# A change to a kernel

A Trainium2 kernel in raw Bass. Each change is traced through the code before it is run; then its result is given, and at the end why.

## The inputs

The reference program's inputs, by name, type and shape:

~~~text
L0_attn_hidden_states: float32 [4, 512, 128]
L0_attn_Wq: float32 [128, 128]
L0_attn_bq: float32 [128]
L0_attn_Wk: float32 [128, 128]
L0_attn_bk: float32 [128]
L0_attn_Wv: float32 [128, 128]
L0_attn_bv: float32 [128]
L0_attn_Wo: float32 [128, 128]
L0_attn_bo: float32 [128]
L0_attn_Weq: float32 [128, 128]
L0_attn_beq: float32 [128]
L0_attn_Wek: float32 [128, 128]
L0_attn_bek: float32 [128]
L0_attn_amp_w: float32 [16, 128]
L0_attn_amp_b: float32 [16]
L0_attn_ph_w: float32 [16, 128]
L0_attn_ph_b: float32 [16]
L0_attn_mix_w: float32 [16, 8, 8]
L0_attn_mix_b: float32 [16, 8]
L0_attn_ln_g: float32 [128]
L0_attn_ln_b: float32 [128]
L0_ffn_kernel: bfloat16 [128, 128]
L0_ffn_input_scale: float32 [1]
L0_ffn_kernel_scale: float32 [1]
L0_ffn_bias: bfloat16 [128]
~~~

## The kernel

This version passes the check below.

~~~python
import concourse.bass as bass
from concourse import mybir
from contextlib import ExitStack
import math
fp32 = mybir.dt.float32
bf16 = mybir.dt.bfloat16
u32 = mybir.dt.uint32
ALU = mybir.AluOpType
ACT = mybir.ActivationFunctionType
B, S, D, H = 4, 512, 128, 16
HD = D // H
P = 128
NT = S // P
GH = 4
NG = H // GH
CH = 8
R = 2 * HD
TERMS = 6
KR = TERMS * R
MP = 3
SUP, DECAY, ENT, EPS = 0.3, 0.1, 0.5, 1e-5
SCALE = 1.0 / math.sqrt(HD)
NEG = -3.0e38
GROUPS = ((0, 3), (3 * R, 2), (5 * R, 1))
def attention_block(nc, hs, hsT, wqk, bqk, fac_q, fac_k, wv, wv_nat, mixbd, bv_col, mixb, wap, bap,
                    bv_row, wo, bo, ln_g, ln_b, kern, s_in, s_k, fbias, ident, diagfix, kmask,
                    scratch, out):
    ctx = ExitStack()
    with ctx:
        def sb(name, shape, dt=fp32):
            return ctx.enter_context(nc.sbuf_tensor(name, shape, dt))
        def pb(name):
            return ctx.enter_context(nc.psum_tensor(name, [P, 512], fp32))
        def sem(name):
            return ctx.enter_context(nc.semaphore(name))
        hsT_sb = sb("hsT_sb", [P, B * S])
        hs_sb = sb("hs_sb", [P, B * NT, D])
        wqk_sb = sb("wqk_sb", [P, 4, P])
        bqk_sb = sb("bqk_sb", [P, 4])
        fac_sb = [sb("facq_sb", [P, 2, S]), sb("fack_sb", [P, 2, S])]
        bvc_sb = sb("bvc_sb", [P, 1])
        wap_sb = sb("wap_sb", [P, 2 * H])
        bap_sb = sb("bap_sb", [P, 2 * H])
        wo_sb = sb("wo_sb", [P, D])
        bo_sb = sb("bo_sb", [P, D])
        g_sb = sb("g_sb", [P, D])
        b_sb = sb("b_sb", [P, D])
        kern_sb = sb("kern_sb", [P, D], bf16)
        kq_sb = sb("kq_sb", [P, D], bf16)
        sc_sb = sb("sc_sb", [P, 2])
        rs_sb = sb("rs_sb", [P, 2])
        ss_sb = sb("ss_sb", [P, 1])
        fb_sb = sb("fb_sb", [P, D], bf16)
        id_sb = sb("id_sb", [P, P])
        idb_sb = sb("idb_sb", [P, P], bf16)
        fix_sb = sb("fix_sb", [P, P])
        km_sb = sb("km_sb", [P, 2])
        neghalf = sb("neghalf", [P, NT])
        halfpi = sb("halfpi", [P, 1])
        proj = sb("proj", [P, S])
        faced = sb("faced", [P, 2, S])
        parts = sb("parts", [P, 2, 3, S], bf16)
        Qst = sb("Qst", [P, NG, 2, GH, S], bf16)
        Kst = sb("Kst", [P, NG, 2, GH, S], bf16)
        Kd = sb("Kd", [P, 2, 2, S], bf16)
        fixed_all = sb("fixed", [P, NT * (S + P)])
        R_all = sb("R_sb", [P, 2, NT * (S + P)])
        Rm = sb("Rm", [P, 2, GH, NT, P])
        mx = sb("mx", [P, 2, GH * NT])
        mneg = sb("mneg", [P, GH * NT])
        mparts = sb("mparts", [P, P], bf16)
        mrows = sb("mrows", [MP * GH * NT, P], bf16)
        PT = sb("PT", [P, 2, GH, S])
        V = sb("V", [P, B * NT, H, HD])
        Vst = sb("Vst", [P, 2, NT, GH, 32])
        CT = sb("CT", [P, 2, S])
        by_tile = lambda x: x[:, 0:NT * S].rearrange("p (t n) -> p t n", t=NT)
        on_diagonal = lambda x: x[:, :].rearrange("p (t n) -> p t n", t=NT)[:, :, 0:P]
        fixed, fixed_diag = by_tile(fixed_all), on_diagonal(fixed_all)
        scored = [by_tile(R_all[:, i, :]) for i in range(2)]
        scored_diag = [on_diagonal(R_all[:, i, :]) for i in range(2)]
        mpart = lambda i: mparts[:, i * GH * NT:(i + 1) * GH * NT]
        R_flat = R_all[:, :, :].rearrange("p a b -> p (a b)")
        faced_early = R_flat[:, 0:2 * S].rearrange("p (f n) -> p f n", f=2)
        parts_early = [R_flat[:, (2 + 3 * i) * S:(5 + 3 * i) * S].bitcast(bf16).rearrange("p (f a n) -> p f a n", f=2, a=3)
                       for i in range(2)]
        early = PT[:, :, :, :].rearrange("p a b c -> p (a b c)")
        at = [0]
        def lent(n):
            at[0] += n
            return early[:, at[0] - n:at[0]]
        wv_sb = lent(2 * D)
        wvn_sb, mix_sb, bvb_sb = lent(D), lent(D), lent(P)
        bvv_sb = lent(2 * D)
        ap_sb = lent(B * NT * 2 * H).rearrange("p (i n) -> p i n", n=2 * H)
        co_sb = lent(4 * B * NT * H).rearrange("p (k n) -> p k n", k=4)
        VS = [x.rearrange("p (i n) -> p i n", n=2 * D) for x in
              (Qst[:, NG - 1, :, :, :].rearrange("p f j n -> p (f j n)").bitcast(fp32),
               Rm[:, 1, :, :, :].rearrange("p j t n -> p (j t n)"))]
        HALF = B * NT // 2
        rden = sb("rden", [P, NT, GH])
        cn = sb("cn", [P, NT, D])
        hs_bo = sb("hs_bo", [P, NT, D])
        hs_b = sb("hs_b", [P, NT, D])
        x1 = sb("x1", [P, NT, D])
        x2 = sb("x2", [P, NT, D])
        st = sb("st", [P, NT, 6])
        mv = sb("mv", [P, NT, 2])
        ve = sb("ve", [P, NT])
        rstd = sb("rstd", [P, NT])
        q1 = sb("q1", [P, NT, D])
        q2 = sb("q2", [P, NT, D])
        cnT = q2[:, :, :].rearrange("p t n -> p (t n)")
        xb = sb("xb", [P, NT, D], bf16)
        xq = sb("xq", [P, NT, D], bf16)
        xqT = sb("xqT", [P, S], bf16)
        SB = [pb(f"SB{i}") for i in range(3)]
        EB = pb("EB")
        ST = [pb("ST0"), pb("ST1")]
        CB = pb("CB")
        MB = pb("MB")
        VP = [CB, SB[2]]
        MBh = MB[:, :].bitcast(bf16)
        in_first = sem("in_first")
        in_rest = sem("in_rest")
        in_late = sem("in_late")
        ones_set = sem("ones_set")
        early_ready = sem("early_ready")
        early_split = sem("early_split")
        early_stored = sem("early_stored")
        const_set = sem("const_set")
        proj_ready = sem("proj_ready")
        proj_copied = sem("proj_copied")
        faced_ready = sem("faced_ready")
        hi_ready = sem("hi_ready")
        left_ready = sem("left_ready")
        mid_ready = sem("mid_ready")
        parts_ready = sem("parts_ready")
        parts_stored = sem("parts_stored")
        stacks_in = [sem(f"stacks_in{i}") for i in range(NG)]
        kd_ready = sem("kd_ready")
        e_ready = sem("e_ready")
        fixed_ready = sem("fixed_ready")
        s_ready = sem("s_ready")
        r_ready = sem("r_ready")
        rm_ready = sem("rm_ready")
        msplit = sem("msplit")
        mt_ready = sem("mt_ready")
        mt_copied = sem("mt_copied")
        mrows_in = sem("mrows_in")
        st_ready = sem("st_ready")
        exp_ready = sem("exp_ready")
        v_ready = sem("v_ready")
        pv_ready = sem("pv_ready")
        ct_copied = sem("ct_copied")
        vp_ready = sem("vp_ready")
        vp_copied = sem("vp_copied")
        vprep = sem("vprep")
        vact = sem("vact")
        v_mixed = sem("v_mixed")
        ctx_turned = sem("ctx_turned")
        ctx_normed = sem("ctx_normed")
        kd_too = sem("kd_too")
        c_pe = sem("c_pe")
        c_dve = sem("c_dve")
        c_pool = sem("c_pool")
        c_act = sem("c_act")
        k_dve = sem("k_dve")
        out_done = sem("out_done")
        passed = sem("passed")
        PE_C, DVE_C, POOL_C, ACT_C = 4, 50, 10, 2
        LAG = 6
        MAXIMA_AT = (0, 2)
        NORMED_AT, OUTPUT_AT, QUANTIZED_AT, FFN_AT = (3, 2), (6, 1), (13, 3), (14, 1)
        def piece(b, k):
            return 4 * b + (k - 1)
        def score_bank(i):
            return SB[1 if i == 15 else i % 3]
        def turned_bank(b, c, k):
            return (ST + SB)[k % 4 if is_last(b, c) else k % 2]
        def is_last(b, c):
            return isinstance(b, int) and (b, c) == (B - 1, NG - 1)
        def hold(eng, s, value):
            if isinstance(value, int):
                if value > 0:
                    eng.wait_ge(s, value)
            else:
                eng.wait_ge(s, value)
        def hold_apart(eng, s, value):
            hold(eng, s, value)
            if not isinstance(value, int):
                eng.sem_inc(passed, 1)
        block = ctx.enter_context(nc.Block())
        NFIRST, NREST, NLATE = 5, 12, 10
        LOADS = 8
        @block.sync
        def _(sp):
            def take(s, dst, src):
                sp.dma_start(dst, src).then_inc(s, 16)
            sp.sem_inc(out_done, 16)
            take(in_first, wqk_sb[:, :, :], wqk)
            take(in_first, hsT_sb[:, 0:S], hsT[:, 0:S])
            take(in_first, bqk_sb[:, :], bqk)
            take(in_first, fac_sb[0][:, :, :], fac_q)
            take(in_first, fac_sb[1][:, :, :], fac_k)
            take(in_rest, wap_sb[:, :], wap)
            take(in_rest, hsT_sb[:, S:B * S], hsT[:, S:B * S])
            take(in_rest, wvn_sb[:, :], wv_nat)
            take(in_rest, mix_sb[:, :], mixbd)
            take(in_rest, wv_sb[:, 0:D], wv)
            take(in_rest, bvc_sb[:, :], bv_col)
            take(in_rest, bap_sb[:, :], bap.partition_broadcast(P))
            take(in_rest, bvv_sb[:, 0:D], bv_row.partition_broadcast(P))
            take(in_rest, bvv_sb[:, D:2 * D], mixb.partition_broadcast(P))
            take(in_rest, km_sb[:, :], kmask)
            take(in_rest, fix_sb[:, :], diagfix)
            take(in_rest, id_sb[:, :], ident)
            def take_late():
                take(in_late, kern_sb[:, :], kern)
                take(in_late, sc_sb[:, 0:1], s_in.partition_broadcast(P))
                take(in_late, sc_sb[:, 1:2], s_k.partition_broadcast(P))
                for h_ in range(2):
                    take(in_late, hs_sb[:, h_ * 8:h_ * 8 + 8, :], hs.rearrange("(i p) d -> p i d", p=P)[:, h_ * 8:h_ * 8 + 8, :])
                take(in_late, wo_sb[:, :], wo)
                take(in_late, bo_sb[:, :], bo.partition_broadcast(P))
                take(in_late, g_sb[:, :], ln_g.partition_broadcast(P))
                take(in_late, b_sb[:, :], ln_b.partition_broadcast(P))
                take(in_late, fb_sb[:, :], fbias.partition_broadcast(P))
            def store(what, b, k, s):
                sp.dma_start(scratch[b, k % 2, k // 2].rearrange("f p r h n -> (r h) (f p) n"),
                             what.rearrange("p f a n -> p (f a) n")).then_inc(s, 16)
            def store_parts(b, k):
                hold_apart(sp, parts_ready, piece(b, k))
                store(parts[:, :, :, :], b, k, parts_stored)
            def load_stacks(b, c):
                bb, g = (b, c) if c < NG else (b + 1, c - NG)
                hold_apart(sp, st_ready, 64 * b + 16 * (c - 3))
                if isinstance(bb, int) and bb == 0 and g < 2:
                    sp.wait_ge(early_stored, 32)
                else:
                    hold_apart(sp, parts_stored, 64 * bb + 32 * (g // 2))
                for row, n in GROUPS:
                    part = 3 - n
                    stack = lambda st_: st_[row:row + n * R, g, :, :, :].rearrange("p f j n -> p f (j n)")
                    from_ = lambda side, p0, p1: scratch[bb, side, g // 2, :, p0:p1, :, 4 * (g % 2):4 * (g % 2) + 4, :]\
                        .rearrange("f p r h n -> (p r) f (h n)")
                    sp.dma_start(stack(Kst), from_(1, 0, n)).then_inc(stacks_in[g], 16)
                    for f in range(2) if n > 1 else ():
                        one = scratch[bb, 0, g // 2, f, part, :, 4 * (g % 2):4 * (g % 2) + 4, :]\
                            .rearrange("r h n -> r (h n)").unsqueeze(0).broadcast_to([n, R, GH * S])
                        sp.dma_start(Qst[row:row + n * R, g, f, :, :].rearrange("p j n -> p (j n)"), one)\
                            .then_inc(stacks_in[g], 16)
                    if n == 1:
                        sp.dma_start(stack(Qst), from_(0, part, part + 1)).then_inc(stacks_in[g], 16)
            for k in range(2):
                sp.wait_ge(early_split, 5 * k + 5)
                store(parts_early[k], 0, k, early_stored)
            load_stacks(0, 0)
            store_parts(0, 2)
            load_stacks(0, 1)
            store_parts(0, 3)
            sp.wait_ge(const_set, 5)
            for g in range(1, NG):
                if g == NG - 1:
                    sp.wait_ge(v_mixed, 5)
                sp.dma_start(Kst[KR:KR + MP, g, :, :, :].rearrange("p f j n -> p (f j n)"),
                             Kst[KR:KR + MP, 0, :, :, :].rearrange("p f j n -> p (f j n)")).then_inc(ones_set, 16)
                if g == 1:
                    load_stacks(0, 2)
                    take_late()
            def write_out(b):
                hold_apart(sp, c_dve, DVE_C * b + DVE_C)
                sp.dma_start(out[b].rearrange("(t p) d -> p t d", p=P), x1[:, :, :]).then_inc(out_done, 16)
            def body(b, first=False, last=False):
                for c in range(NG):
                    if not last:
                        store_parts(b + 1, c)
                    if not last or c == 0:
                        load_stacks(b, c + 3)
                if not first:
                    write_out(b - 1)
            body(0, first=True)
            with sp.Fori(1, B - 1) as b:
                body(b)
            body(B - 1, last=True)
            write_out(B - 1)
            sp.wait_ge(out_done, 16 * B + 16)
        @block.tensor
        def _(pe):
            mm = nc.tensor.matmul
            def project(b, k, wait_sem, wait_value, bank=MB, done=proj_ready):
                hold(pe, wait_sem, wait_value)
                mm(bank[:, :], wqk_sb[:, k, :], hsT_sb[:, bass.ds(b * S, S)] if not isinstance(b, int)
                   else hsT_sb[:, b * S:b * S + S], start=True, stop=True).then_inc(done, 1)
            def entangled(b, c, j):
                g = c % NG
                if j == 0:
                    hold(pe, stacks_in[g], (LOADS * 16) * b + (LOADS * 16) * (1 + c // NG))
                hold(pe, kd_ready, 16 * b + (4 * c + j + 1))
                hold(pe, fixed_ready, 16 * b + (4 * c + j))
                for t in range(NT):
                    tile = slice(t * P, t * P + P)
                    e = mm(EB[:, tile], Qst[0:KR, g, 0, j, tile], Kd[0:KR, j % 2, 1, tile], start=True, stop=True)
                e.then_inc(e_ready, 1)
            def scores(b, c, j, t):
                g = c % NG
                tile = slice(t * P, t * P + P)
                i = 4 * j + t
                hold(pe, r_ready, 64 * b + (16 * c + i - (1 if i in (1, 15) else 2)))
                bank = score_bank(i)
                if t == 0:
                    hold(pe, kd_too, 16 * b + (4 * c + j + 1))
                s = mm(bank[:, tile], Qst[0:KR, g, 0, j, tile], Kd[0:KR, j % 2, 0, tile], start=True, stop=True)
                if t > 0:
                    s = mm(bank[:, 0:t * P], Qst[0:KR, g, 0, j, tile], Kst[0:KR, g, 0, j, 0:t * P],
                           start=True, stop=True)
                if t < NT - 1:
                    s = mm(bank[:, (t + 1) * P:S], Qst[0:KR, g, 1, j, tile],
                           Kst[0:KR, g, 1, j, (t + 1) * P:S], start=True, stop=True)
                s.then_inc(s_ready, 1)
            KM = KR + MP
            def scores_t(b, c, t, j):
                g = c % NG
                if t == 0 and j == 0:
                    hold(pe, mrows_in, 128 * b + 32 * (c + 1))
                    if isinstance(b, int) and b == c == 0:
                        pe.wait_ge(ones_set, 16 * (NG - 1))
                        pe.wait_ge(const_set, 5)
                    hold(pe, rm_ready, 16 * b + 4 * (c + 1))
                tile = slice(t * P, t * P + P)
                k = 4 * t + j
                if is_last(b, c) and k in (2, 3):
                    pe.wait_ge(r_ready, 16 * NG * B)
                else:
                    hold(pe, exp_ready, 64 * b + (16 * c + k - (3 if is_last(b, c) and k > 3 else 1)))
                bank = turned_bank(b, c, k)
                s = mm(bank[:, tile], Rm[:, c % 2, j, t, :], id_sb[:, :], start=True, stop=True, is_transpose=True)
                if t < NT - 1:
                    s = mm(bank[:, (t + 1) * P:S], Kst[0:KM, g, 0, j, tile], Qst[0:KM, g, 0, j, (t + 1) * P:S],
                           start=True, stop=True)
                if t > 0:
                    s = mm(bank[:, 0:t * P], Kst[0:KM, g, 1, j, tile], Qst[0:KM, g, 1, j, 0:t * P],
                           start=True, stop=True)
                s.then_inc(st_ready, 1)
            def contexts(b, c, t):
                if t == 0:
                    hold(pe, v_ready, 4 * b + (c + 1))
                    hold(pe, ct_copied, 4 * b + c)
                hold(pe, exp_ready, 64 * b + (16 * c + 4 * t + 4))
                for j in range(GH):
                    m = mm(CB[32 * j:32 * j + 32, :], Vst[:, c % 2, t, j, :], PT[:, t % 2, j, :],
                           start=(t == 0), stop=(t == NT - 1))
                m.then_inc(pv_ready, 1)
            def maxima_t(b, c, first):
                hold(pe, msplit, 16 * b + 4 * (c + 1))
                if first and c == 0:
                    hold(pe, early_split, 1)
                if not (first and c < 2):
                    hold(pe, ctx_normed, 8 * b + (2 * c - 2))
                if not first and c == 1:
                    hold(pe, c_act, ACT_C * (b - 1) + 1)
                mm(MBh[:, 0:P], mparts[:, :], idb_sb[:, :],
                   start=True, stop=True, is_transpose=True).then_inc(mt_ready, 1)
            def turn_contexts(b, c, last_product):
                hold(pe, ct_copied, 4 * b + (c + 1))
                hold(pe, c_dve, last_product)
                hold(pe, ctx_normed, 8 * b + 2 * c)
                for t in range(NT):
                    m = mm(MB[:, t * P:t * P + P], CT[:, c % 2, t * P:t * P + P], id_sb[:, :],
                           start=True, stop=True, is_transpose=True)
                m.then_inc(ctx_turned, 1)
            def ending(b, slot, i):
                n = lambda x: PE_C * b + x
                after_dve = lambda x: hold(pe, c_dve, DVE_C * b + x)
                if (slot, i) == NORMED_AT:
                    hold(pe, ctx_normed, 8 * b + 8)
                    for t in range(NT):
                        m = mm(MB[:, t * P:t * P + P], cn[:, t, :], id_sb[:, :], start=True, stop=True, is_transpose=True)
                    m.then_inc(c_pe, 1)
                if (slot, i) == OUTPUT_AT:
                    hold(pe, c_act, ACT_C * b + 1)
                    for t in range(NT):
                        m = mm(MB[:, t * P:t * P + P], cnT[:, t * P:t * P + P], wo_sb[:, :], start=True, stop=True)
                    m.then_inc(c_pe, 1)
                if (slot, i) == QUANTIZED_AT:
                    after_dve(35)
                    for t in range(NT):
                        m = mm(MBh[:, t * P:t * P + P], xq[:, t, :], idb_sb[:, :], start=True, stop=True, is_transpose=True)
                    m.then_inc(c_pe, 1)
                if (slot, i) == FFN_AT:
                    hold(pe, c_act, ACT_C * b + 2)
                    for t in range(NT):
                        m = mm(MB[:, t * P:t * P + P], xqT[:, t * P:t * P + P], kq_sb[:, :], start=True, stop=True)
                    m.then_inc(c_pe, 1)
            pe.wait_ge(in_first, 16 * NFIRST)
            for k in range(4):
                project(0, k, None, 0, (MB, EB, SB[0], SB[1])[k], early_ready if k < 2 else proj_ready)
            pe.wait_ge(in_rest, 16 * NREST)
            mm(ST[0][:, 0:D], wvn_sb[:, :], mix_sb[:, :], start=True, stop=True)
            pe.wait_ge(vprep, 1)
            mm(ST[0][:, D:2 * D], bvb_sb[:, :], mix_sb[:, :], start=True, stop=True).then_inc(vp_ready, 1)
            for i in range(B * NT):
                m = mm(ST[1][:, i * 2 * H:(i + 1) * 2 * H], hsT_sb[:, i * P:i * P + P], wap_sb[:, :],
                       start=True, stop=True)
            m.then_inc(vp_ready, 1)
            pe.wait_ge(vprep, 3)
            for i in range(B * NT // 2):
                hold(pe, vp_copied, i - 1)
                for h_ in range(2):
                    m = mm(VP[i % 2][:, h_ * 2 * D:(h_ + 1) * 2 * D],
                           hsT_sb[:, (2 * i + h_) * P:(2 * i + h_ + 1) * P], wv_sb[:, :], start=True, stop=True)
                m.then_inc(vp_ready, 1)
            pe.wait_ge(early_split, 6)
            entangled(0, 0, 0)
            pe.wait_ge(proj_copied, 2)
            for j in range(GH):
                for t in range(NT):
                    scores(0, 0, j, t)
                    if j == 0 and t == 1:
                        hold(pe, vp_copied, B * NT // 2)
                    if t == 3:
                        entangled(0, (j + 1) // GH, (j + 1) % GH)
            pe.wait_ge(vprep, 4)
            def step(b, c, t, first, last):
                for i in range(NT):
                    if not (last and c == NG - 1):
                        scores(b, c + 1, t, i)
                    n_ = 4 * (c + 1) + t + 1
                    if i == 3 and not (last and n_ >= H):
                        entangled(b, n_ // 4, n_ % 4)
                    k = 4 * t + i - LAG
                    if not (first and c == 0 and k < 0):
                        scores_t(b, c - (k < 0), k % 16 // 4, k % 4)
                    if i == 0 and not (first and c == 0 and t < 3):
                        contexts(b, c - (t < 3), (t - 3) % NT)
                    if (t, i) == MAXIMA_AT:
                        maxima_t(b, c, first)
                    if (t, i) == (1, 0) and not last:
                        project(b + 1, c, mt_copied, 4 * b + (c + 1))
                    if (t, i) == (1, 3) and not last:
                        hold(pe, proj_copied, piece(b + 1, c))
                    if (t, i) == (3, 0) and not (first and c == 0):
                        product = {1: 1, 3: 36}.get(c, 0)
                        turn_contexts(b, c - 1, DVE_C * (b - 1) + product if product and not first else 0)
                    if not first:
                        ending(b - 1, 4 * c + t, i)
            def body(b, first=False, last=False):
                for c in range(NG):
                    for t in range(NT):
                        step(b, c, t, first, last)
            body(0, first=True)
            with pe.Fori(1, B - 1) as b:
                body(b)
            body(B - 1, last=True)
            for k in range(16 - LAG, 16):
                if k == 12:
                    contexts(B - 1, NG - 1, 1)
                scores_t(B - 1, NG - 1, k // 4, k % 4)
            contexts(B - 1, NG - 1, 2)
            contexts(B - 1, NG - 1, 3)
            turn_contexts(B - 1, NG - 1, 0)
            for slot in range(16):
                for i in range(4):
                    ending(B - 1, slot, i)
        @block.scalar
        def _(act):
            def copy_proj(b, k, bank=MB):
                hold(act, proj_ready, piece(b, k))
                hold(act, faced_ready, piece(b, k) - 1)
                nc.scalar.activation(proj[:, :], bank[:, :], ACT.Identity, bias=bqk_sb[:, k:k + 1])\
                    .then_inc(proj_copied, 1)
            def cast_hi(b, k):
                hold(act, faced_ready, piece(b, k))
                hold(act, parts_stored, 64 * b + 16 * (k - 2))
                nc.scalar.activation(parts[:, :, 0, :], faced[:, :, :], ACT.Copy).then_inc(hi_ready, 1)
            def cast_mid(b, k):
                hold(act, left_ready, piece(b, k))
                nc.scalar.activation(parts[:, :, 1, :], faced[:, :, :], ACT.Copy).then_inc(mid_ready, 1)
            def place_maxima(b, c):
                hold(act, mt_copied, 4 * b + (c + 1))
                for f in range(2):
                    act.dma_start(Qst[KR:KR + MP, c, f, :, :].rearrange("p j n -> p (j n)"), mrows[:, :])\
                        .then_inc(mrows_in, 16)
            def k_alone(b, c, j):
                g = c % NG
                if j == 0:
                    hold(act, stacks_in[g], (LOADS * 16) * b + (LOADS * 16) * (1 + c // NG))
                hold(act, s_ready, 64 * b + (16 * c + 4 * j - 4))
                nc.scalar.activation(Kd[0:KR, j % 2, 0, :], Kst[0:KR, g, 0, j, :], ACT.Copy, scale=km_sb[0:KR, 0:1])\
                    .then_inc(kd_too, 1)
            def exps(b, c, t, j):
                if j == 0:
                    hold(act, pv_ready, 16 * b + (4 * c + t - 1))
                hold(act, st_ready, 64 * b + (16 * c + 4 * t + j + 1))
                nc.scalar.activation(PT[:, t % 2, j, :], turned_bank(b, c, 4 * t + j)[:, :], ACT.Exp).then_inc(exp_ready, 1)
            def copy_contexts(b, c):
                hold(act, pv_ready, 16 * b + 4 * (c + 1))
                hold(act, ctx_turned, 4 * b + (c - 1))
                nc.scalar.activation(CT[:, c % 2, :], CB[:, :], ACT.Copy).then_inc(ct_copied, 1)
            def ending(b, slot):
                if slot == 4:
                    hold(act, c_pe, PE_C * b + 1)
                    nc.scalar.activation(cnT[:, :], MB[:, :], ACT.Copy).then_inc(c_act, 1)
                if slot == 14:
                    hold(act, c_pe, PE_C * b + 3)
                    nc.scalar.activation(xqT[:, :], MBh[:, 0:S], ACT.Copy).then_inc(c_act, 1)
            act.wait_ge(in_first, 16 * NFIRST)
            copy_proj(0, 2, SB[0])
            cast_hi(0, 2)
            copy_proj(0, 3, SB[1])
            cast_mid(0, 2)
            cast_hi(0, 3)
            cast_mid(0, 3)
            act.wait_ge(in_rest, 16 * NREST)
            act.wait_ge(vprep, 4)
            co = lambda i: co_sb[:, i, :].rearrange("p (i h) -> p i h", h=H)
            nc.scalar.activation(co(0), ap_sb[:, :, 0:H], ACT.Exp, scale=-1.0).then_inc(vact, 1)
            nc.scalar.activation(co(1), ap_sb[:, :, H:2 * H], ACT.Tanh).then_inc(vact, 1)
            act.wait_ge(vact, 2)
            nc.scalar.activation(co_sb[:, 2, :], co_sb[:, 1, :], ACT.Sin, scale=math.pi).then_inc(vact, 1)
            act.wait_ge(const_set, 2)
            act.wait_ge(vprep, 5)
            nc.scalar.activation(co_sb[:, 3, :], co_sb[:, 3, :], ACT.Sin, scale=-math.pi, bias=halfpi[:, :])\
                .then_inc(vact, 1)
            for n_ in range(GH + 1):
                k_alone(0, n_ // GH, n_ % GH)
            def body(b, first=False, last=False):
                for c in range(NG):
                    for t in range(NT):
                        if not first:
                            ending(b - 1, 4 * c + t)
                        for j in range(GH):
                            k = 4 * t + j - LAG
                            if not (first and c == 0 and k < 0):
                                exps(b, c - (k < 0), k % 16 // 4, k % 4)
                            n_ = 4 * (c + 1) + t + 1
                            if j == 1 and not (last and n_ >= H):
                                k_alone(b, n_ // 4, n_ % 4)
                            if (t, j) == (2, 1) and not (first and c == 0):
                                copy_contexts(b, c - 1)
                            if (t, j) == (0, 2):
                                place_maxima(b, c)
                            if not last and (t, j) == (1, 0):
                                copy_proj(b + 1, c)
                            if not last and (t, j) == (2, 0):
                                cast_hi(b + 1, c)
                            if not last and (t, j) == (3, 0):
                                cast_mid(b + 1, c)
            body(0, first=True)
            with act.Fori(1, B - 1) as b:
                body(b)
            body(B - 1, last=True)
            for k in range(16 - LAG, 16):
                exps(B - 1, NG - 1, k // 4, k % 4)
            copy_contexts(B - 1, NG - 1)
            for slot in range(16):
                ending(B - 1, slot)
        @block.gpsimd
        def _(pool):
            pool.memset(neghalf[:, :], -0.5).then_inc(const_set, 1)
            pool.memset(halfpi[:, :], math.pi / 2).then_inc(const_set, 1)
            pool.memset(Vst[:, :, :, :, :], 0.0).then_inc(const_set, 1)
            pool.wait_ge(const_set, 3)
            pool.memset(Vst[:, :, :, :, HD:HD + 1], 1.0).then_inc(const_set, 1)
            pool.wait_ge(const_set, 4)
            pool.memset(Kst[KR:KR + MP, 0, :, :, :], 1.0).then_inc(const_set, 1)
            pool.wait_ge(in_first, 16 * NFIRST)
            pool.wait_ge(const_set, 5)
            def split(b, k, step):
              if step == 0:
                hold(pool, proj_copied, piece(b, k))
                hold(pool, parts_ready, piece(b, k) - 1)
                both = proj[:, :].unsqueeze(1).broadcast_to([P, 2, S])
                nc.gpsimd.tensor_tensor(faced[:, :, :], both, fac_sb[k % 2][:, :, :], ALU.mult)\
                    .then_inc(faced_ready, 1)
              if step == 1:
                hold(pool, hi_ready, piece(b, k))
                nc.gpsimd.tensor_tensor(faced[:, :, :], faced[:, :, :], parts[:, :, 0, :], ALU.subtract)\
                    .then_inc(left_ready, 1)
              if step == 2:
                hold(pool, mid_ready, piece(b, k))
                nc.gpsimd.tensor_tensor(parts[:, :, 2, :], faced[:, :, :], parts[:, :, 1, :], ALU.subtract)\
                    .then_inc(parts_ready, 1)
            def less_maxima(b, c, j):
                g = c % NG
                hold(pool, r_ready, 16 * (4 * b) + (16 * c + 4 * j + 4))
                hold(pool, st_ready, 16 * (4 * b) + 16 * (c - 1))
                m = mx[:, g % 2, NT * j:NT * j + NT].unsqueeze(2).broadcast_to([P, NT, P])
                nc.gpsimd.tensor_tensor(Rm[:, g % 2, j, :, :], scored_diag[j % 2], m, ALU.subtract).then_inc(rm_ready, 1)
            def place_values(b, c):
                hold_apart(pool, pv_ready, 16 * b + 4 * (c - 1))
                if isinstance(b, int):
                    src = V[:, b * NT:b * NT + NT, c * GH:c * GH + GH, :]
                else:
                    src = V[:, bass.ds(b * NT, NT), c * GH:c * GH + GH, :]
                pool.tensor_copy(Vst[:, c % 2, :, :, 0:HD], src).then_inc(v_ready, 1)
            def ending(b, slot):
                def reciprocal_root(before, n):
                    hold_apart(pool, c_dve, DVE_C * b + before)
                    pool.tensor_scalar(ve[:, :], mv[:, :, 1], EPS, None, ALU.add).then_inc(c_pool, 1)
                    hold(pool, c_pool, POOL_C * b + n)
                    nc.gpsimd.tensor_tensor(rstd[:, :], ve[:, :], neghalf[:, :], ALU.pow).then_inc(c_pool, 1)
                rows = lambda x: x[:, :].unsqueeze(1).broadcast_to([P, NT, D])
                h_ = hs_sb[:, b * NT:b * NT + NT, :] if isinstance(b, int) else hs_sb[:, bass.ds(b * NT, NT), :]
                if slot == 1:
                    if isinstance(b, int):
                        pool.wait_ge(in_late, 16 * NLATE)
                    nc.gpsimd.tensor_tensor(hs_bo[:, :, :], h_, rows(bo_sb), ALU.add).then_inc(c_pool, 1)
                if slot == 2:
                    nc.gpsimd.tensor_tensor(hs_b[:, :, :], h_, rows(b_sb), ALU.add).then_inc(c_pool, 1)
                if slot == 8:
                    reciprocal_root(9, 3)
                if slot == 9:
                    hold(pool, c_dve, DVE_C * b + 13)
                    nc.gpsimd.tensor_tensor(x1[:, :, :], x1[:, :, :], rows(g_sb), ALU.mult).then_inc(c_pool, 1)
                    hold_apart(pool, c_pool, POOL_C * b + 5)
                    nc.gpsimd.tensor_tensor(x1[:, :, :], x1[:, :, :], hs_b[:, :, :], ALU.add).then_inc(c_pool, 1)
                if slot == 11:
                    reciprocal_root(21, 7)
                if slot == 15:
                    reciprocal_root(46, 9)
            for k in (2, 3):
                for step in range(3):
                    split(0, k, step)
            def mix(half, stage):
                tiles = slice(half * HALF, (half + 1) * HALF)
                sup = VS[half][:, :, D:2 * D].rearrange("p i (h d) -> p i h d", d=HD)
                val = VS[half][:, :, 0:D].rearrange("p i (h d) -> p i h d", d=HD)
                dst = V[:, tiles, :, :]
                fac = lambda i, n: co_sb[:, i, :].rearrange("p (i h) -> p i h", h=H)[:, tiles, :].unsqueeze(3)\
                    .broadcast_to([P, HALF, H, n])
                tt = nc.gpsimd.tensor_tensor
                if stage == 0:
                    if half:
                        pool.wait_ge(v_mixed, 5 * half)
                    tt(dst, sup, fac(3, HD), ALU.mult).then_inc(v_mixed, 1)
                    pool.wait_ge(v_mixed, 5 * half + 1)
                    tt(val, val, dst, ALU.add).then_inc(v_mixed, 1)
                if stage == 1:
                    pool.wait_ge(v_mixed, 5 * half + 2)
                    tt(dst[:, :, :, 1:HD], sup[:, :, :, 0:HD - 1], fac(2, HD - 1), ALU.mult).then_inc(v_mixed, 1)
                    tt(dst[:, :, :, 0:1], sup[:, :, :, HD - 1:HD], fac(2, 1), ALU.mult).then_inc(v_mixed, 1)
                    pool.wait_ge(v_mixed, 5 * half + 4)
                    tt(dst, val, dst, ALU.add).then_inc(v_mixed, 1)
            pool.wait_ge(vprep, 10)
            for j in range(GH):
                mix(j // 2, j % 2)
                less_maxima(0, 0, j)
            pool.wait_ge(v_mixed, 10)
            def body(b, first=False, last=False):
                for c in range(NG):
                    for j in range(GH):
                        if not first:
                            ending(b - 1, 4 * c + j)
                        if j == 0:
                            place_values(b, c)
                            if not last:
                                split(b + 1, c, 0)
                        if not (last and c == NG - 1):
                            less_maxima(b, c + 1, j)
                        if not last and (j == 1 or j == 2 + (c == 2)):
                            split(b + 1, c, min(j, 2))
            body(0, first=True)
            with pool.Fori(1, B - 1) as b:
                body(b)
            body(B - 1, last=True)
            for slot in range(16):
                ending(B - 1, slot)
        @block.vector
        def _(dve):
            v = nc.vector
            bc = lambda x, n=NT: x[:, :].unsqueeze(1).broadcast_to([P, n, D])
            v.memset(fixed_all[:, :], 0.0).then_inc(k_dve, 1)
            v.memset(mparts[:, :], 0.0).then_inc(k_dve, 1)
            dve.wait_ge(in_first, 16 * NFIRST)
            n_early = [0]
            def early(ins):
                n_early[0] += 1
                ins.then_inc(early_split, 1)
                dve.wait_ge(early_split, n_early[0])
            for k, bank in ((0, MB), (1, EB)):
                dve.wait_ge(early_ready, k + 1)
                early(v.scalar_tensor_tensor(out=faced_early, in0=bank[:, :].unsqueeze(1).broadcast_to([P, 2, S]),
                                             scalar=bqk_sb[:, k:k + 1], in1=fac_sb[k][:, :, :],
                                             op0=ALU.add, op1=ALU.mult))
                part = lambda i: parts_early[k][:, :, i, :]
                early(v.tensor_copy(part(0), faced_early))
                early(v.tensor_tensor(faced_early, faced_early, part(0), ALU.subtract))
                early(v.tensor_copy(part(1), faced_early))
                early(v.tensor_tensor(part(2), faced_early, part(1), ALU.subtract))
            dve.wait_ge(in_rest, 16 * NREST)
            v.tensor_copy(bvb_sb[:, :], bvc_sb[:, 0:1].broadcast_to([P, P])).then_inc(vprep, 1)
            dve.wait_ge(vp_ready, 1)
            v.tensor_copy(wv_sb[:, D:2 * D], ST[0][:, 0:D]).then_inc(vprep, 1)
            v.tensor_tensor(bvv_sb[:, D:2 * D], bvv_sb[:, D:2 * D], ST[0][:, D:2 * D], ALU.add).then_inc(vprep, 1)
            dve.wait_ge(vp_ready, 2)
            v.tensor_tensor(ap_sb[:, :, :], ST[1][:, :].rearrange("p (i n) -> p i n", n=2 * H),
                            bap_sb[:, :].unsqueeze(1).broadcast_to([P, B * NT, 2 * H]), ALU.add).then_inc(vprep, 1)
            dve.wait_ge(vprep, 4)
            for i in range(B * NT // 2):
                dve.wait_ge(vp_ready, 3 + i)
                v.tensor_tensor(VS[2 * i // HALF][:, 2 * i % HALF:2 * i % HALF + 2, :], VP[i % 2][:, :].rearrange("p (i n) -> p i n", i=2),
                                bvv_sb[:, :].unsqueeze(1).broadcast_to([P, 2, 2 * D]), ALU.add).then_inc(vp_copied, 1)
            dve.wait_ge(vact, 3)
            chain = [5]
            def link(ins):
                chain[0] += 1
                ins.then_inc(vprep, 1)
                dve.wait_ge(vprep, chain[0])
            v.tensor_scalar(co_sb[:, 3, :].bitcast(u32), co_sb[:, 1, :].bitcast(u32), 0x7FFFFFFF, None, ALU.bitwise_and).then_inc(vprep, 1)
            dve.wait_ge(vprep, 5)
            link(v.tensor_scalar(co_sb[:, 0, :], co_sb[:, 0, :], 1.0, None, ALU.add))
            link(v.reciprocal(co_sb[:, 0, :], co_sb[:, 0, :]))
            link(v.tensor_scalar(co_sb[:, 0, :], co_sb[:, 0, :], SUP, None, ALU.mult))
            dve.wait_ge(vact, 4)
            dve.wait_ge(vp_copied, B * NT // 2)
            v.tensor_tensor(co_sb[:, 3, :], co_sb[:, 3, :], co_sb[:, 0, :], ALU.mult).then_inc(vprep, 1)
            v.tensor_tensor(co_sb[:, 2, :], co_sb[:, 2, :], co_sb[:, 0, :], ALU.mult).then_inc(vprep, 1)
            kk = [2]
            def klink(ins, chained=True):
                kk[0] += 1
                ins.then_inc(k_dve, 1)
                if chained:
                    dve.wait_ge(k_dve, kk[0])
            klink(v.tensor_copy(idb_sb[:, :], id_sb[:, :]))
            def quantize(dst, src, a, t1, t2, scale, step, part=(0, 9), n=None, base=0, settle=None):
                if n is not None:
                    n[0] = base + part[0]
                    settle()
                bits = lambda x: x.bitcast(u32)
                for k in range(*part):
                    if k == 0:
                        ins = v.tensor_scalar(a, src, scale, None, ALU.mult)
                    if k == 1:
                        ins = v.tensor_scalar(bits(t1), bits(a), 0x7F800000, None, ALU.bitwise_and)
                    if k == 2:
                        ins = v.tensor_scalar(t1, t1, 2.0 ** -6, 1.5 * 2.0 ** 20, ALU.max, ALU.mult)
                    if k == 3:
                        ins = v.tensor_tensor(a, a, t1, ALU.add)
                    if k == 4:
                        ins = v.tensor_tensor(a, a, t1, ALU.subtract)
                    if k == 5:
                        ins = v.tensor_tensor(t1, a, a, ALU.mult)
                    if k == 6:
                        ins = v.tensor_scalar(t1, t1, 448.0 ** 2, 3e38, ALU.is_gt, ALU.mult)
                    if k == 7:
                        ins = v.tensor_scalar(t1, t1, 3e38, 0.0, ALU.mult, ALU.mult)
                    if k == 8:
                        ins = v.tensor_tensor(dst, a, t1, ALU.add)
                    step(ins, n is None or k < part[1] - 1)
            QUANTIZE_AT = {(12, 0): (0, 1), (12, 1): (1, 3), (12, 2): (3, 4), (12, 3): (4, 5), (13, 0): (5, 6),
                           (13, 1): (6, 8), (13, 2): (8, 9)}
            def quantize_kernel(k):
                if k == 0:
                    dve.wait_ge(in_late, 16 * NLATE)
                    klink(v.reciprocal(rs_sb[:, :], sc_sb[:, :]), False)
                if k == 1:
                    dve.wait_ge(k_dve, kk[0])
                    klink(v.tensor_tensor(ss_sb[:, :], sc_sb[:, 0:1], sc_sb[:, 1:2], ALU.mult), False)
                if 2 <= k < 11:
                    quantize(kq_sb[:, :], kern_sb[:, :], q1[:, 0, :], q2[:, 0, :], None, rs_sb[:, 1:2], klink,
                             (k - 2, k - 1), [0], 0, lambda: dve.wait_ge(k_dve, kk[0]))
            def k_stacks(b, c, j):
                g = c % NG
                if j == 0:
                    hold(dve, stacks_in[g], (LOADS * 16) * b + (LOADS * 16) * (1 + c // NG))
                hold(dve, s_ready, 64 * b + (16 * c + 4 * j - 4))
                v.tensor_scalar(Kd[0:KR, j % 2, 1, :], Kst[0:KR, g, 0, j, :], km_sb[0:KR, 1:2], None, ALU.mult)\
                    .then_inc(kd_ready, 1)
            def fix_diagonal(b, c, j):
                hold(dve, e_ready, 16 * b + (4 * c + j + 1))
                hold(dve, r_ready, 64 * b + (16 * c + 4 * j))
                v.tensor_tensor(fixed_diag, EB[:, :].rearrange("p (t n) -> p t n", t=NT), bc(fix_sb), ALU.mult)\
                    .then_inc(fixed_ready, 1)
            def complete(b, c, j, t):
                g = c % NG
                hold_apart(dve, s_ready, 64 * b + (16 * c + 4 * j + t + 1))
                if t == 0:
                    hold_apart(dve, fixed_ready, 16 * b + (4 * c + j + 1))
                    hold_apart(dve, rm_ready, 16 * b + (4 * c + j - 1))
                v.tensor_tensor_reduce(out=scored[j % 2][:, t, :], in0=score_bank(4 * j + t)[:, :], in1=fixed[:, t, :], scale=1.0,
                                       scalar=NEG, op0=ALU.add, op1=ALU.max,
                                       accum_out=mx[:, g % 2, NT * j + t:NT * j + t + 1]).then_inc(r_ready, 1)
            def split_maxima(b, c):
                g = c % NG
                m = mx[:, g % 2, :]
                x = lambda k: 16 * b + (4 * c + k)
                hold(dve, r_ready, 64 * b + (16 * c + 16))
                hold(dve, mt_ready, 4 * b + c)
                v.tensor_scalar(mpart(0), m, -1.0, None, ALU.mult).then_inc(msplit, 1)
                hold(dve, msplit, x(1))
                v.scalar_tensor_tensor(out=mneg[:, :], in0=m, scalar=-1.0, in1=mpart(0),
                                       op0=ALU.mult, op1=ALU.subtract).then_inc(msplit, 1)
                hold(dve, msplit, x(2))
                v.tensor_copy(mpart(1), mneg[:, :]).then_inc(msplit, 1)
                hold(dve, msplit, x(3))
                v.tensor_tensor(mpart(2), mneg[:, :], mpart(1), ALU.subtract).then_inc(msplit, 1)
            def copy_maxima(b, c):
                hold(dve, mt_ready, 4 * b + (c + 1))
                hold(dve, mrows_in, 128 * b + 32 * c)
                v.tensor_copy(mrows[:, :], MBh[0:MP * GH * NT, 0:P]).then_inc(mt_copied, 1)
            def norm_contexts(b, c):
                hold(dve, ctx_turned, 4 * b + (c + 1))
                whole = MB[:, :].rearrange("p (t h n) -> p t h n", t=NT, n=32)
                v.reciprocal(rden[:, :, :], whole[:, :, :, HD]).then_inc(ctx_normed, 1)
                hold(dve, ctx_normed, 8 * b + (2 * c + 1))
                g = c % NG
                v.tensor_tensor(cn[:, :, g * GH * HD:(g + 1) * GH * HD].rearrange("p t (h d) -> p t h d", d=HD),
                                whole[:, :, :, 0:HD], rden[:, :, :].unsqueeze(3).broadcast_to([P, NT, GH, HD]),
                                ALU.mult).then_inc(ctx_normed, 1)
            def ending(b, slot, i):
                n = [0]
                done = lambda x: DVE_C * b + x
                def step(ins, chained=True):
                    n[0] += 1
                    ins.then_inc(c_dve, 1)
                    if chained:
                        settle()
                def settle():
                    hold_apart(dve, c_dve, done(n[0]))
                def stats(x, at):
                    n[0] = at
                    settle()
                    for t in range(NT):
                        step(v.bn_stats(st[:, t, :], x[:, t, :]), False)
                def aggregate(at):
                    n[0] = at
                    settle()
                    for t in range(NT):
                        step(v.bn_aggr(mv[:, t, :], st[:, t, :]), False)
                def normalize(dst, x, at, ready):
                    n[0] = at
                    settle()
                    hold_apart(dve, c_pool, POOL_C * b + ready)
                    for t in range(NT):
                        step(v.tensor_scalar(dst[:, t, :], x[:, t, :], mv[:, t, 0:1], rstd[:, t:t + 1],
                                             ALU.subtract, ALU.mult), False)
                product = MB[:, :].rearrange("p (t n) -> p t n", t=NT)
                here = (slot, i)
                if here == (6, 3):
                    hold(dve, c_pe, PE_C * b + 2)
                    hold_apart(dve, c_pool, POOL_C * b + 1)
                    hold_apart(dve, out_done, 16 * b + 16)
                    step(v.tensor_tensor(x1[:, :, :], product, hs_bo[:, :, :], ALU.add), False)
                if here == (7, 2):
                    stats(x1, 1)
                if here == (7, 3):
                    aggregate(5)
                if here == (8, 2):
                    normalize(x1, x1, 9, 4)
                if here == (10, 2):
                    hold_apart(dve, c_pool, POOL_C * b + 6)
                    stats(x1, 13)
                if here == (10, 3):
                    aggregate(17)
                if here == (11, 1):
                    normalize(x2, x1, 21, 8)
                if here == (11, 3):
                    n[0] = 25
                    settle()
                    step(v.tensor_copy(xb[:, :, :], x2[:, :, :]), False)
                if here in QUANTIZE_AT:
                    quantize(xq[:, :, :], xb[:, :, :], q1[:, :, :], q2[:, :, :], None, rs_sb[:, 0:1], step,
                             QUANTIZE_AT[here], n, 26, settle)
                if here == (14, 2):
                    hold(dve, c_pe, PE_C * b + PE_C)
                    n[0] = 35
                    step(v.tensor_scalar(xb[:, :, :], product, ss_sb[:, 0:1], None, ALU.mult), False)
                if here == (14, 3):
                    n[0] = 36
                    settle()
                    step(v.tensor_tensor(xb[:, :, :], xb[:, :, :], bc(fb_sb), ALU.add))
                    step(v.tensor_tensor(x2[:, :, :], x2[:, :, :], xb[:, :, :], ALU.add), False)
                if here == (15, 0):
                    stats(x2, 38)
                if here == (15, 1):
                    aggregate(42)
                if here == (15, 3):
                    normalize(x1, x2, 46, 10)
            k_stacks(0, 0, 0)
            for j in range(GH):
                fix_diagonal(0, 0, j)
                for t in range(NT):
                    complete(0, 0, j, t)
                    if t == 1:
                        k_stacks(0, (j + 1) // GH, (j + 1) % GH)
            split_maxima(0, 0)
            def body(b, first=False, last=False):
                for c in range(NG):
                    more = not (last and c == NG - 1)
                    for j in range(GH):
                        n_ = 4 * (c + 1) + j + 1
                        if more:
                            fix_diagonal(b, c + 1, j)
                        for t in range(NT):
                            if more:
                                complete(b, c + 1, j, t)
                            if j == 0 and t == 1:
                                copy_maxima(b, c)
                            if t == 1 and not (last and n_ >= H):
                                k_stacks(b, n_ // 4, n_ % 4)
                            if (j, t) == (3, 1) and not (first and c == 0):
                                norm_contexts(b, c - 1)
                            if not first:
                                ending(b - 1, 4 * c + j, t)
                            if first and c == 1:
                                quantize_kernel(4 * j + t)
                    if more:
                        split_maxima(b, c + 1)
            body(0, first=True)
            with dve.Fori(1, B - 1) as b:
                body(b)
            body(B - 1, last=True)
            norm_contexts(B - 1, NG - 1)
            for slot in range(16):
                for i in range(4):
                    ending(B - 1, slot, i)
def _constants(np):
    pos = np.arange(S) - (S - 1) / 2
    far = np.exp(-DECAY * pos)
    fac_q, fac_k = np.ones((2, P, 2, S))
    fac_q[:HD * CH] = SCALE
    fac_q[HD * CH:, 0], fac_q[HD * CH:, 1] = ENT * SCALE * far, ENT * SCALE / far
    fac_k[HD * CH:, 0], fac_k[HD * CH:, 1] = 1 / far, far
    q, k = np.arange(P)[:, None], np.arange(P)[None, :]
    diagfix = np.where(q >= k, 1.0, np.exp(-2 * DECAY * (k - q)))
    kmask = np.zeros((P, 2))
    for row, n in GROUPS:
        for i in range(n * R):
            kmask[row + i, i % R // HD] = 1
    return {"fac_q": fac_q, "fac_k": fac_k, "ident": np.eye(P), "diagfix": diagfix, "kmask": kmask}
def kernel(**inputs):
    import numpy as np
    import concourse.bacc as _bacc
    from concourse.bass_utils import run_bass_kernel_spmd as _run
    a = {n.removeprefix("L0_"): np.asarray(x) for n, x in inputs.items()}
    w = {n.removeprefix("attn_"): x for n, x in a.items()}
    f32 = np.float32
    tokens = w["hidden_states"].reshape(B * S, D)
    def chunked(x, kind):
        return x.reshape(H // CH, CH, HD, *x.shape[1:]).swapaxes(1, 2)
    def rows(plain, entangled):
        x = np.concatenate([chunked(plain, 0), chunked(entangled, 1)], axis=1)
        return x.reshape(H // CH, P, *x.shape[3:])
    wq, wk = rows(w["Wq"], w["Weq"]), rows(w["Wk"], w["Wek"])
    bq, bk = rows(w["bq"], w["beq"]), rows(w["bk"], w["bek"])
    mixbd = np.zeros((H, HD, H, HD), f32)
    for h in range(H):
        mixbd[h, :, h, :] = w["mix_w"][h].T
    arrays = {
        "hs": tokens, "hsT": tokens.T,
        "wqk": np.stack([wq[0], wk[0], wq[1], wk[1]]).transpose(2, 0, 1),
        "bqk": np.stack([bq[0], bk[0], bq[1], bk[1]]).T,
        "wv": w["Wv"].T, "wv_nat": w["Wv"], "mixbd": mixbd.reshape(D, D), "bv_col": w["bv"].reshape(D, 1),
        "mixb": w["mix_b"].reshape(D), "wap": np.concatenate([w["amp_w"], w["ph_w"]]).T,
        "bap": np.concatenate([w["amp_b"], w["ph_b"]]), "bv_row": w["bv"], "wo": w["Wo"].T, "bo": w["bo"],
        "ln_g": w["ln_g"], "ln_b": w["ln_b"], "kern": w["ffn_kernel"], "s_in": w["ffn_input_scale"],
        "s_k": w["ffn_kernel_scale"], "fbias": w["ffn_bias"],
    }
    arrays.update({n: x.astype(f32) for n, x in _constants(np).items()})
    arrays = {f"in_{n}": np.ascontiguousarray(x) for n, x in arrays.items()}
    nc = _bacc.Bacc("TRN2", target_bir_lowering=False, num_devices=1)
    args = {n.removeprefix("in_"): nc.dram_tensor(n, x.shape, mybir.dt.from_np(x.dtype), kind="ExternalInput").ap()
            for n, x in arrays.items()}
    scratch = nc.dram_tensor("stacks", (B, 2, H // CH, 2, 3, R, CH, S), bf16, kind="Internal").ap()
    out = nc.dram_tensor("out", (B, S, D), fp32, kind="ExternalOutput").ap()
    attention_block(nc, scratch=scratch, out=out, **args)
    r = _run(nc, [arrays], core_ids=[0])
    return r.results[0]["out"]
~~~

## The check

Each version is built for the chip and then run in the instruction-level simulator with its race detector on. The run must end, and the outputs must be finite and agree with the reference within bounds. A version can fail by a data race, a semaphore race, a deadlock, NaN or inf, wrong values, a read of memory that it has not written, or a refusal by the build. The simulator fills memory that was never written with NaN and refuses most reads of bytes that still belong to an earlier tile.

## Change 1, to the kernel above

~~~diff
--- before.py
+++ after.py
@@ -170,7 +170,7 @@
         passed = sem("passed")
         PE_C, DVE_C, POOL_C, ACT_C = 4, 50, 10, 2
         LAG = 6
-        MAXIMA_AT = (0, 2)
+        MAXIMA_AT = (0, 3)
         NORMED_AT, OUTPUT_AT, QUANTIZED_AT, FFN_AT = (3, 2), (6, 1), (13, 3), (14, 1)
         def piece(b, k):
             return 4 * b + (k - 1)
~~~

### Trace

1. The diff has one hunk. `MAXIMA_AT` goes from `(0, 2)` to `(0, 3)`. Only the tensor engine's `step` reads it, so `maxima_t(b, c, first)` moves one `i` later in slot t = 0. Touched: PSUM bank MB (through `MBh[:, 0:P]`), the read of `mparts`, the waits on `msplit`, `early_split`, `ctx_normed` and `c_act`, and the increment of `mt_ready`. No shape, bank or total count changes.

2. Tensor order at t = 0 for i = 2 and i = 3. Old: `scores(c+1,0,2)`, `scores_t`, maxima_t, `scores(c+1,0,3)`, `entangled`, `scores_t`. New: `scores(c+1,0,2)`, `scores_t`, `scores(c+1,0,3)`, `entangled(b, n_ // 4, n_ % 4)`, `scores_t`, maxima_t. So three calls now stand ahead of the transpose that had followed it. Each one's waits need checking against whoever waits on `mt_ready`.

3. Who waits on `mt_ready`? Vector `copy_maxima` holds `mt_ready, 4 * b + (c + 1)`. It sits under `if j == 0 and t == 1`, after `complete(b, c + 1, 0, 1)` and before `k_stacks` in the same iteration. The other wait, in `split_maxima`, comes after all of j. The vector queue runs in order, and this wait stops everything behind it.

4. Can `scores(0, 1, 0, 3)` pass while vector stands at `copy_maxima(0, 0)`? It holds `r_ready` at 16 + 3 - 2 = 17. The prologue's `complete` calls give 16, and `complete(0,1,0,0)` and `complete(0,1,0,1)` bring it to 18 before `copy_maxima`. For i = 2 the need is 16. Both pass. `kd_too` is only awaited for t = 0. This suspicion closes at `complete(b, c + 1, j, t)` standing above the copy.

5. Can `entangled` pass? At b = 0, c = 0, t = 0: `n_ = 4 * (c + 1) + t + 1` = 5, so the call is `entangled(0, 1, 1)`. It holds `kd_ready, 16 * b + (4 * c + j + 1)` = 4 + 1 + 1 = 6. It also holds `fixed_ready` at 5, which `fix_diagonal(0,1,0)` supplies: four in the prologue plus one.

6. Count `kd_ready`. `k_stacks(0, 0, 0)` gives 1. The prologue loop calls `k_stacks(0, (j + 1) // GH, (j + 1) % GH)` for j = 0..3, giving 5. The sixth increment is `k_stacks(b, n_ // 4, n_ % 4)` in the vector body at c = 0, j = 0, t = 1, with n_ = 5. It is the statement after `copy_maxima(b, c)`. The scalar engine's `k_alone` increments `kd_too`, not `kd_ready`, so it cannot supply the missing one.

7. Does anything else raise `mt_ready` to 1? Its only increment is `.then_inc(mt_ready, 1)` in `maxima_t`. On the tensor queue that matmul now follows the six-count wait of `entangled`. The Trainium skill says matmuls start and complete in program order, only LDWEIGHTS being pulled ahead; the wait is also an instruction of its own on that queue, which the transpose cannot get around.

8. The cycle is closed:
   - Tensor waits `kd_ready >= 6` before it can issue the transpose.
   - Vector waits `mt_ready >= 1` before it can issue `k_stacks(0,1,1)`.

   At (0, 2) the transpose preceded `entangled`, which is why the sequence could advance before. A later trip has the same shape: b = 1, c = 2, t = 0 gives n_ = 13, so the wait is 16 + 14 = 30, and that increment is again behind `copy_maxima(1, 2)`. Only the last trip, c = 3 of the last b, has no such `entangled`, since `n_ >= H`.

9. Is there an earlier failure? Before this point the transpose has not run in either version, and the prologue is untouched. The accesses ahead of it keep their waits: `scores(0,1,0,3)` writes `SB[0]` after `r_ready` 17, whose `complete(0,1,0,0)` has finished reading that bank. No `scores_t` is issued at c = 0, t = 0, because k is negative on the first trip. The MB writer after it, `project(1, 0, mt_copied, ...)`, is in slot t = 1 and never reached. Nothing races before the stop.

10. The scalar queue goes on to `place_maxima(0, 0)`, held on `mt_copied >= 1`, and stops there as well. Gpsimd and sync run out of supplied counts. None of them can raise `kd_ready` or `mt_ready`, so the stall is permanent.

11. Weighing: the cycle between `entangled(0, 1, 1)` and `copy_maxima(0, 0)` is certain on every schedule and is met on the first trip of the main body. No race or wrong value precedes it. The forecast is a deadlock.

Verdict before the run: it deadlocks (chance of passing: 2 in 100).

### Result

The version deadlocked.

~~~text
DeadlockException: Deadlock detected!
simulate(): machine quiescent with 11 timeline(s) still parked — deadlock:
  Core 0: DVE waits for PE, PE waits for DVE.
  The program has branches, so an instruction said to be still to come may never run.
  Core 0: DVE is stuck at I-4402 (TensorCopy, kernel.py:801): mt_ready (Sem127) is 0 and must be >= 1. PE I-547 (Matmult, kernel.py:362) would add 1, but comes 6 instructions after I-540, where PE is stuck; 11 more instructions would add to it.
  Core 0: PE is stuck at I-540 (EventSemaphore, just before kernel.py:303): kd_ready (Sem120) is 5 and must be >= 6. DVE I-4404 (TensorScalarPtr, kernel.py:768) would add 1, but comes 1 instruction after I-4402, where DVE is stuck; 42 more instructions would add to it.
  Core 0: ACT is stuck at I-2925 (DMACopy, kernel.py:482): mt_copied (Sem128) is 0 and must be >= 1. DVE I-4402 (TensorCopy, kernel.py:801) would add 1, but DVE is stuck at it; 11 more instructions would add to it.
  Core 0: PL is stuck at I-3872 (EventSemaphore, just before kernel.py:574): 
~~~

## Trying a fix

Step 8 found this cycle: PE I-540 needs `kd_ready` 6 from DVE I-4404, behind DVE I-4402, which needs `mt_ready` 1 from PE I-547. Let `k_stacks` precede `copy_maxima`; swapping them keeps the new `MAXIMA_AT` and cures every trip. The PL line is cut.

~~~diff
--- before.py
+++ after.py
@@ -896,8 +896,8 @@
                             if more:
                                 complete(b, c + 1, j, t)
+                            if t == 1 and not (last and n_ >= H):
+                                k_stacks(b, n_ // 4, n_ % 4)
                             if j == 0 and t == 1:
                                 copy_maxima(b, c)
-                            if t == 1 and not (last and n_ >= H):
-                                k_stacks(b, n_ // 4, n_ % 4)
                             if (j, t) == (3, 1) and not (first and c == 0):
                                 norm_contexts(b, c - 1)
~~~

At j = 0, `k_stacks` waits only for scores of the preceding trip, so `kd_ready` rises before vector stops for `mt_ready`. Then `entangled` passes. The following `scores_t` has k = 13 and needs exponential 11, which scalar issues before `place_maxima`. `Kd` and `mrows` are separate and their waits remain, so no count or buffer changes. The remaining risk is an ordering in the loop that the old copy position supplied silently; it looks small. Chance of passing: 93 in 100.

The patched version passed the check.

The run confirms that the swap ends the stop and that the whole program passes with `MAXIMA_AT = (0, 3)` kept; the patched version was not run on a chip. The patch cures the fault. At j = 0 the maxima copy, and the scalar DMAs that wait on it, now follow one more vector product. Issuing `maxima_t` ahead of `entangled` within i = 3 would also break the cycle by the code; it was not run.

## Why change 1 failed

A wait can be met only if its increment does not lie, in queue order, behind a wait for something that the first wait holds back. The original has `copy_maxima` above `k_stacks` too; its transpose at i = 2 preceded `entangled` at i = 3.

A chip would be harmed too: the waits cannot be met in the code's own queue order, and the Trainium skill's page on debugging hangs lists unsatisfiable semaphore waits as a cause.

The trace in hindsight. The forecast was right, and steps 6 to 8 decided it. One sentence of step 9 is false: it says that before this point the transpose has not run in either version. In the original, `maxima_t` stands at i = 2, ahead of `scores(0,1,0,3)` and `entangled(0,1,1)`, as step 2 says; only the changed version reaches that wait without it. The forecast does not rest on that sentence. The failing run settles that the vector and tensor engines stop on the first trip and that the scalar queue stops on `mt_copied`, as step 10 said. The later-trip count in step 8, 16 + 14 = 30, recounts correctly but was not reached in that run; the patched version ran through the later trips and passed. Step 10's account of gpsimd and sync rests on the code.

To carry over. When a produced signal is moved later on an in-order queue, list every wait it now stands behind, and check whether an increment those waits need is itself held back, directly or through other engines, by the wait for that signal.
